# Convolutions, token shift, row and column WKV attention, and feed-forward

A Trainium2 kernel in raw Bass, and a series of changes to it. Each change is traced through the code, then its result is given.

The kernel runs pointwise and banded depthwise convolutions, a layer-normed shift, WKV attention and a feed-forward stage one after another, passing tensors through DRAM. In `attention`, PE projects k, v and r into PSUM banks, ACT evacuates them, and Pool and DVE process each tile in 7 row units and 7 column units while ACT supplies the exponentials and logarithms. A finished image then goes through `project_out` on PE into two alternating banks `o_ps`, `add_residual` on DVE into `Y`, `squares` on ACT for the norm sums, and `store` on SP, which reloads `Y` for the next image. Images have 28 columns in 14 pairs and 7 groups, and counted semaphores (`out_ps_ready`, `tok_done`, `sq_done`, `y_loaded`, `stored`) order these engines.

## The inputs

The reference program's inputs, by name, type and shape:

~~~text
x: float32 [16, 192, 56, 56]
L0_conv_pw_w: float32 [192, 192]
L0_conv_pw_g: float32 [192]
L0_conv_pw_b: float32 [192]
L0_conv_pw_m: float32 [192]
L0_conv_pw_v: float32 [192]
L0_conv_dwk_w: float32 [192, 1, 13, 13]
L0_conv_dwk_g: float32 [192]
L0_conv_dwk_b: float32 [192]
L0_conv_dwk_m: float32 [192]
L0_conv_dwk_v: float32 [192]
L0_conv_dw1_w: float32 [192]
L0_conv_dw1_g: float32 [192]
L0_conv_dw1_b: float32 [192]
L0_conv_dw1_m: float32 [192]
L0_conv_dw1_v: float32 [192]
L1_conv_ln1_g: float32 [192]
L1_conv_ln1_b: float32 [192]
L1_conv_ln2_g: float32 [192]
L1_conv_ln2_b: float32 [192]
L1_conv_gamma1: float32 [192]
L1_conv_gamma2: float32 [192]
L1_conv_att_alpha: float32 [4]
L1_conv_att_w1: float32 [192, 1, 1, 1]
L1_conv_att_w3: float32 [192, 1, 3, 3]
L1_conv_att_w5: float32 [192, 1, 5, 5]
L1_conv_att_wk: float32 [192, 192]
L1_conv_att_wv: float32 [192, 192]
L1_conv_att_wr: float32 [192, 192]
L1_conv_att_wo: float32 [192, 192]
L1_conv_sp_decay: float32 [2, 192]
L1_conv_sp_first: float32 [2, 192]
L1_conv_ffn_alpha: float32 [4]
L1_conv_ffn_w1: float32 [192, 1, 1, 1]
L1_conv_ffn_w3: float32 [192, 1, 3, 3]
L1_conv_ffn_w5: float32 [192, 1, 5, 5]
L1_conv_ffn_wk: float32 [768, 192]
L1_conv_ffn_wv: float32 [192, 768]
L1_conv_ffn_wr: float32 [192, 192]
~~~

## The kernel

This version passes the check below. Parts that the changes do not touch are left out, as marked.

~~~python
from contextlib import ExitStack
import concourse.bass as bass
from concourse import mybir
F32 = mybir.dt.float32
F32R = mybir.dt.float32r
ALU = mybir.AluOpType
ACT = mybir.ActivationFunctionType
AX_X = mybir.AxisListType.X
C = 192
W = 56
HW = W * W
CT = 96
KT = C // CT
HID = 4 * C
HT = HID // 128
G = 8
NG = C // G
PJ = W // 2
K13, K5, K3 = 13, 5, 3
PITCH = 62
PXC = 2 * W
PXP = PITCH + W
JC = 4
NCH = PJ // JC
TC = JC * PXC
NQ = NCH
UNITS = 2 * NQ
ROWS_AT = [3, 5, 6, 8, 9, 11, 12]
RESIDUAL_AT = [5, 7, 8, 10, 11, 12, 13]
RING = 4
QT = HW // NQ
QW = W // NQ
LN_EPS = 1e-5
BN_EPS = 1e-5
NEG = -1e30
VEC = ["pw_v", "dwk_v", "dw1_v", "pw_g", "dwk_g", "dw1_g", "pw_b", "dwk_b", "dw1_b",
       "pw_m", "dwk_m", "dw1_m", "dw1_w", "ln1_g", "ln1_b", "ln2_g", "ln2_b", "gamma1", "gamma2",
       "dec0", "dec1", "first0", "first1"]
NV = len(VEC)
V = {n: i for i, n in enumerate(VEC)}
# ... lines 41 to 46 left out
def dram(t, offset, pattern):
    return bass.AP(t.tensor, offset, pattern)
def taps_view(ap, k, centre):
    return free(ap, [[PITCH, k], [1, k]], centre - (k // 2) * (PITCH + 1))
def rounded(ap):
    return ap.bitcast(F32R)
# ... lines 53 to 57 left out
class Mem:
    def __init__(self, nc, ctx):
        self.nc, self.ctx = nc, ctx
    def sb(self, name, shape, dt=F32):
        return self.ctx.enter_context(self.nc.sbuf_tensor(name, shape, dt))
    def ps(self, name, shape=(128, 512)):
        return self.ctx.enter_context(self.nc.psum_tensor(name, list(shape), F32))
    def sem(self, name):
        return self.ctx.enter_context(self.nc.semaphore(name))
# ... lines 67 to 72 left out
def band_blocks(ap, count):
    return free(ap, [[PITCH, count], [1, W]])
def blocks(ap):
    return ap.rearrange("p (n w) -> p n w", w=W)
# ... lines 77 to 80 left out
def by_group(t):
    return t[:, :, :].rearrange("p (g c) j -> p g (c j)", g=NG)
def prepare(nc, ins, keep, wpw, shift_pw, f13_d, f5a_d, f5f_d, sa_d, sf_d, bias_d):
    with ExitStack() as ctx:
# ... lines 85 to 142 left out
        def _(dve):
            done = [0]
            def link(ins_):
                done[0] += 1
                ins_.then_inc(step, 1)
                dve.wait_ge(step, done[0])
            link(dve.memset(f13[:, :, :], 0.0))
            link(dve.memset(f5[:, :, :, :], 0.0))
# ... lines 151 to 154 left out
            dve.scalar_tensor_tensor(uw[:, :, :], rates[:, :, 2:4], 1.0 / HW,
                                     keep.decay[:, :, :], ALU.mult, ALU.add).then_inc(var_ready, 1)
            dve.wait_ge(root, 2)
            link(dve.reciprocal(sd[:, :, :], sd[:, :, :]))
# ... lines 159 to 207 left out
        def _(act):
            act.wait_ge(var_ready, 2)
            act.activation(sd[:, :, :], sd[:, :, :], ACT.Sqrt).then_inc(root, 1)
            act.activation(cd[:, :, :], cd[:, :, :], ACT.Sqrt).then_inc(root, 1)
            act.wait_ge(var_ready, 3)
            act.activation(keep.bonus[:, :, :], uw[:, :, :], ACT.Exp).then_inc(expo, 1)
            act.wait_ge(step, folds[0])
            act.dma_start(f13_d.rearrange("(k p) n -> p k n", p=CT), f13[:, :, :]).then_inc(stored, 16)
            act.dma_start(f5a_d.rearrange("(k p) n -> p k n", p=CT), f5[:, 0]).then_inc(stored, 16)
            act.dma_start(f5f_d.rearrange("(k p) n -> p k n", p=CT), f5[:, 1]).then_inc(stored, 16)
            act.dma_start(sa_d.rearrange("(k p) n -> p k n", p=CT), edge[:, 0]).then_inc(stored, 16)
            act.dma_start(sf_d.rearrange("(k p) n -> p k n", p=CT), edge[:, 1]).then_inc(stored, 16)
            act.dma_start(bias_d, sd[0:1, 0, :]).then_inc(stored, 16)
            act.wait_ge(stored, 96)
def pointwise(nc, B, x, wpw, shift_pw, xpw_d):
    with ExitStack() as ctx:
# ... lines 224 to 226 left out
        NB = 7
# ... lines 228 to 232 left out
        PAIRS = PJ // 2
# ... lines 234 to 238 left out
        def _(sp):
            load(sp, 0, 0)
            load(sp, 1, 1)
            with sp.Fori(0, B // 2 - 1) as i:
                for u in range(2):
                    sp.wait_ge(ps_ready, (i * 2 + u + 1) * PAIRS)
                    load(sp, i * 2 + (u + 2), u)
        @block.tensor
        def _(pe):
            with pe.Fori(0, B // 2) as i:
                for u in range(2):
                    pe.wait_ge(loaded[u], i * 16 + 16)
                    for jp in range(PAIRS):
                        pe.wait_ge(ps_free, i * (2 * PAIRS) + (u * PAIRS + jp + 1))
                        bank = ps[jp % NB]
                        for q in range(2):
                            j = 2 * jp + q
                            for k in range(KT):
                                mm = pe.matmul(bank[0:PXC, q * C:(q + 1) * C],
                                               xin[u][:, k, j * PXC:(j + 1) * PXC], wpw[:, k, :],
                                               start=(k == 0), stop=(k == KT - 1))
                        mm.then_inc(ps_ready, 1)
        @block.vector
        def _(dve):
            dve.sem_inc(ps_free, NB)
            with dve.Fori(0, B // 2) as i:
                for u in range(2):
                    dve.wait_ge(stored[u], i * 16 + 16)
                    for jp in range(PAIRS):
                        dve.wait_ge(ps_ready, i * (2 * PAIRS) + (u * PAIRS + jp + 1))
                        dve.tensor_tensor(
                            xp[u][:, :, 2 * jp:2 * jp + 2],
                            ps[jp % NB][0:PXC, 0:2 * C].rearrange("p (q c) -> p c q", q=2),
                            free(shift_pw[0:PXC, :], [[1, C], [0, 2]]), ALU.add).then_inc(ps_free, 1)
        @block.scalar
        def _(act):
            for u in range(2):
                act.sem_inc(stored[u], 16)
            with act.Fori(0, B // 2) as i:
                for u in range(2):
                    act.wait_ge(ps_free, i * (2 * PAIRS) + ((u + 1) * PAIRS + NB))
                    act.dma_start(pair_batch(xpw_d, B, i * 2 + u),
                                  by_group(xp[u])
                                  ).then_inc(stored[u], 16)
            for u in range(2):
                act.wait_ge(stored[u], 16 * (B // 2 + 1))
def depthwise(nc, B, name, src, k, f_d, dst, bias_d, stats):
    dmax, centre, length, cols = band(k)
    BLOCKS = 2 * (2 * dmax + 1)
    N = B * PJ
    assert N <= 512
    with ExitStack() as ctx:
# ... lines 291 to 295 left out
        SLOTS = 4
# ... lines 297 to 317 left out
        BASE = 2 * G
        def channel(i, n):
            group = n // G
            return group % 2, n % G, i * (2 * G) + (n + 1), i + (group // 2 + 1)
# ... lines 322 to 348 left out
        def _(pe):
            pe.sem_inc(conv_done, BASE)
            with pe.Fori(0, NG // 2) as i:
                for n in range(2 * G):
                    u, cc, number, _ = channel(i, n)
                    pe.wait_ge(band_split, number)
                    pe.wait_ge(in_split, number)
                    pe.wait_ge(ps_free, number)
                    order = [0] + [s * d for d in range(1, dmax + 1) for s in (1, -1)]
                    for d in order:
                        lo, hi = max(0, -d), min(PJ, PJ - d)
                        at = PXC * (dmax - d)
                        mm = split_matmul(pe, ps[cc][0:PXC, lo * B:hi * B],
                                          [x[:, at:at + PXC] for x in wp[n % SLOTS]],
                                          [flat(x)[:, (lo + d) * B:(hi + d) * B] for x in zp[n % SLOTS]],
                                          d == 0, d == order[-1])
                    mm.then_inc(conv_done, 1)
        @block.gpsimd
        def _(pool):
            for u in range(2):
                for margin in (slice(0, PITCH), slice(cols - W, cols)):
                    pool.memset(wt[u][:, :, margin], 0.0).then_inc(zeroed, 1)
            with pool.Fori(0, NG // 2) as i:
                for n in range(2 * G):
                    u, cc, _, _ = channel(i, n)
                    p = wp[n % SLOTS]
                    pool.wait_ge(rounded_done, i * (4 * G) + (2 * n + 1))
                    pool.tensor_tensor(rounded(blocks(p[1][:, :])), band_blocks(wt[u][:, cc, :], BLOCKS),
                                       blocks(p[0][:, :]), ALU.subtract).then_inc(band_split, 1)
                    p = zp[n % SLOTS]
                    pool.wait_ge(rounded_done, i * (4 * G) + (2 * n + 2))
                    pool.tensor_tensor(rounded(p[1][:, :, :]), by_pair(raw[u][:, :, cc, :]), p[0][:, :, :],
                                       ALU.subtract).then_inc(in_split, 1)
        @block.vector
        def _(dve):
            s1, s2 = [by_image(s[:, :]) for s in stats]
            dve.memset(s1, 0.0).then_inc(cleared, 1)
            dve.memset(s2, 0.0).then_inc(cleared, 1)
            dve.wait_ge(cleared, 2)
            dve.sem_inc(summed, G + 1)
            dve.sem_inc(squared, G + 1)
            dve.sem_inc(squares_summed, 1)
            with dve.Fori(0, NG // 2) as i:
                for n in range(2 * G):
                    u, cc, number, _ = channel(i, n)
                    o = out[u][:, :, cc, :]
                    dve.wait_ge(ps_free, number + G)
                    dve.wait_ge(squares_summed, number)
                    dve.tensor_mul(sq[:, :, :], o, o).then_inc(squared, 1)
                    dve.wait_ge(summed, number + G)
                    dve.tensor_add(s1, s1, o).then_inc(summed, 1)
                    dve.wait_ge(squared, number + (G + 1))
                    dve.tensor_add(s2, s2, sq[:, :, :]).then_inc(squares_summed, 1)
        @block.scalar
        def _(act):
            act.sem_inc(ps_free, G)
            for u in range(2):
                act.sem_inc(stored[u], 16)
            def round_parts(i, n):
                u, cc, number, loads = channel(i, n)
                act.wait_ge(conv_done, i * (2 * G) + (n + 1 + BASE - SLOTS))
                if cc == 0:
                    act.wait_ge(w_loaded[u], loads * 32)
                    act.wait_ge(in_loaded[u], loads * 32)
                act.activation(rounded(blocks(wp[n % SLOTS][0][:, :])), band_blocks(wt[u][:, cc, :], BLOCKS), ACT.Copy
                               ).then_inc(rounded_done, 1)
                act.activation(rounded(zp[n % SLOTS][0][:, :, :]), by_pair(raw[u][:, :, cc, :]), ACT.Copy
                               ).then_inc(rounded_done, 1)
            def groups(i, last):
                for n in range(2 * G):
                    u, cc, _, _ = channel(i, n)
                    if n + AHEAD < 2 * G or not last:
                        round_parts(i, n + AHEAD)
                    if cc == 0:
                        act.wait_ge(stored[u], i * 16 + 16)
                        act.wait_ge(squared, i * (2 * G) + (G * u + 1))
                        act.wait_ge(summed, i * (2 * G) + (G * u + 1))
                    act.wait_ge(conv_done, i * (2 * G) + (BASE + n + 1))
                    act.activation(out[u][:, :, cc, :], ps[cc][0:PXC, 0:N].rearrange("p (j b) -> p b j", b=B), ACT.Gelu,
                                   bias=col[u][:, cc:cc + 1]).then_inc(ps_free, 1)
                    if cc == G - 1:
                        act.wait_ge(ps_free, i * (2 * G) + (G * (u + 2)))
                        act.dma_start(pair_group(dst, B, i * 2 + u),
                                      out[u][:, :, :, :].rearrange("p b c j -> p (b c j)")).then_inc(stored[u], 16)
            AHEAD = 3
# ... lines 434 to 440 left out
def omni(nc, B, name, src, f_d, s_d, ones, dst, rs, ms):
    dmax, _, length, cols = band(K5)
    BLOCKS = 2 * (2 * dmax + 1)
    N = B * PJ
    ROWS = PXC + 1
    assert N <= 512
    with ExitStack() as ctx:
# ... lines 448 to 452 left out
        SLOTS = 4
        wp = [[m.sb(f"{name}_band{s}_part{n}", [ROWS, BLOCKS * W]) for n in range(2)] for s in range(SLOTS)]
        zp = [[m.sb(f"{name}_in{s}_part{n}", [ROWS, B, 1 + PJ + 1]) for n in range(2)] for s in range(SLOTS)]
        NB = 4
# ... lines 457 to 475 left out
        H = G // 2
        BASE = 2 * G
        W_LOADS, IN_LOADS = 48, 16
# ... lines 479 to 481 left out
        def channel(i, n):
            group = n // G
            return group % 2, n % G, i * (2 * G) + (n + 1), i + (group // 2 + 1)
# ... lines 485 to 511 left out
        def _(pe):
            pe.sem_inc(conv_done, BASE)
            with pe.Fori(0, NG // 2) as i:
                for n in range(2 * G):
                    _, _, number, _ = channel(i, n)
                    pe.wait_ge(band_split, number)
                    pe.wait_ge(in_split, number)
                    pe.wait_ge(ps_free, number)
                    order = [0] + [s * d for d in range(1, dmax + 1) for s in (1, -1)]
                    for d in order:
                        at = PXC * (dmax + d)
                        mm = split_matmul(pe, by_image(ps[n % NB][0:PXC, 0:N]),
                                          [x[:, at:at + PXC] for x in wp[n % SLOTS]],
                                          [x[:, :, 1 + d:1 + d + PJ] for x in zp[n % SLOTS]],
                                          d == 0, d == order[-1])
                    mm.then_inc(conv_done, 1)
        @block.gpsimd
        def _(pool):
            for u in range(2):
                for margin in (slice(0, PITCH), slice(cols - W, cols)):
                    pool.memset(wt[u][0:PXC, :, margin], 0.0).then_inc(zeroed, 1)
            for s in range(SLOTS):
                for x in zp[s]:
                    pool.memset(x[:, :, :], 0.0).then_inc(padded, 1)
            pool.wait_ge(padded, 2 * SLOTS)
            with pool.Fori(0, NG // 2) as i:
                for n in range(2 * G):
                    u, cc, number, _ = channel(i, n)
                    pool.wait_ge(in_high, number)
                    p = zp[n % SLOTS]
                    pool.tensor_tensor(rounded(inner(p[1])), z[u][:, :, cc, :], inner(p[0]), ALU.subtract
                                       ).then_inc(in_split, 1)
        @block.vector
        def _(dve):
# ... lines 546 to 548 left out
            def scale(i, g, half):
                u, _, number, loads = channel(i, g * G)
                part = slice(half * H, (half + 1) * H)
                if half == 0:
                    dve.wait_ge(in_loaded[u], loads * IN_LOADS)
                    dve.wait_ge(conv_done, number + (G - 1))
                dve.tensor_mul(z[u][0:PXC, :, part, :], raw[u][:, :, part, :], of_table(rs_ps)).then_inc(scaled, 1)
            def centre_(i, g, half):
                v = z[g % 2][0:PXC, :, half * H:(half + 1) * H, :]
# ... lines 558 to 565 left out
            def groups(i, last):
                for n in range(2 * G):
                    cc = n % G
                    rest_of_band(i, n)
                    if cc >= H and (n // G == 0 or not last):
                        (scale, centre_)[(cc - H) // 2](i, n // G + 1, cc % 2)
# ... lines 572 to 578 left out
        def _(act):
# ... lines 580 to 582 left out
            act.wait_ge(ones_loaded, 32)
            act.wait_ge(padded, 2 * SLOTS)
            def round_parts(i, n):
                u, cc, number, loads = channel(i, n)
                act.wait_ge(conv_done, i * (2 * G) + (n + 1 + BASE - SLOTS))
                if cc == 0:
                    act.wait_ge(w_loaded[u], loads * W_LOADS)
# ... lines 590 to 594 left out
            def groups(i, last):
                for n in range(2 * G):
                    u, cc, _, _ = channel(i, n)
                    if n + AHEAD < 2 * G or not last:
                        round_parts(i, n + AHEAD)
                    if cc == 0:
                        act.wait_ge(stored[u], i * 16 + 16)
                    act.wait_ge(conv_done, i * (2 * G) + (BASE + n + 1))
                    act.activation(out[u][:, :, cc, :], by_image(ps[n % NB][0:PXC, 0:N]), ACT.Copy
                                   ).then_inc(ps_free, 1)
                    if cc == G - 1:
                        act.wait_ge(ps_free, i * (2 * G) + (G * (u + 1) + NB))
                        act.dma_start(pair_group(dst, B, i * 2 + u),
                                      out[u][:, :, :, :].rearrange("p b c j -> p (b c j)")).then_inc(stored[u], 16)
            AHEAD = 3
# ... lines 610 to 614 left out
            for u in range(2):
                act.wait_ge(stored[u], 16 * (NG // 2 + 1))
def norm_scales(nc, name, s1, s2, s1_d=None, s2_d=None, kept_d=None):
    with ExitStack() as ctx:
        m = Mem(nc, ctx)
# ... lines 620 to 628 left out
        def _(sp):
            if s1_d is not None:
                sp.dma_start(s1[:, :], s1_d).then_inc(loaded, 16)
                sp.dma_start(s2[:, :], s2_d).then_inc(loaded, 16)
            if kept_d is not None:
                sp.dma_start(kept_d, s1[:, :]).then_inc(kept, 16)
                sp.wait_ge(kept, 16)
        @block.vector
        def _(dve):
            if s1_d is not None:
                dve.wait_ge(loaded, 32)
            dve.tensor_scalar_mul(mean[:, :], s1[:, :], 1.0 / C).then_inc(step, 1)
            dve.wait_ge(step, 1)
            dve.tensor_mul(t[:, :], mean[:, :], mean[:, :]).then_inc(step, 1)
            dve.wait_ge(step, 2)
            dve.scalar_tensor_tensor(s2[:, :], s2[:, :], 1.0 / C, t[:, :], ALU.mult, ALU.subtract
                                     ).then_inc(step, 1)
            dve.wait_ge(step, 3)
            dve.tensor_scalar(s2[:, :], s2[:, :], 0.0, LN_EPS, ALU.max, ALU.add).then_inc(var_ready, 1)
            dve.wait_ge(root, 1)
            dve.reciprocal(s2[:, :], s2[:, :]).then_inc(step, 1)
            dve.wait_ge(step, 4)
            if kept_d is not None:
                dve.wait_ge(kept, 16)
            dve.tensor_mul(s1[:, :], mean[:, :], s2[:, :]).then_inc(step, 1)
        @block.scalar
        def _(act):
            act.wait_ge(var_ready, 1)
            act.activation(s2[:, :], s2[:, :], ACT.Sqrt).then_inc(root, 1)
def turned(bank, rows):
    return free(bank[0:rows, :], [[PXC, JC], [-1, PXC]], PXC - 1)
def by_pixel(ap):
    return ap.rearrange("p (j r w) -> p j r w", j=JC, r=2)
def attention(nc, B, keep, mix_d, y_d, sy_d, tok_d, s1_d, s2_d):
    LOW, END = 128, C - 128
    TILES = 3 * (B // 2)
    XR = NCH + 2
    CY = C + 1
    with ExitStack() as ctx:
# ... lines 668 to 670 left out
        Y = m.sb("residual_pairs", [PXC, CY, PJ])
# ... lines 672 to 692 left out
        O = [m.sb(f"run_max{u}", [128, 1 + QT]) for u in range(RING)]
        AX = [m.sb(f"decay_exponent{u}", [128, QT]) for u in range(2)]
        A = [m.ps(f"decay_factor{u}") for u in range(2)]
        E = [m.sb(f"input_factor{u}", [128, QT]) for u in range(RING)]
        EV = [m.sb(f"input_times_v{u}", [128, QT]) for u in range(2)]
        PQ = m.ps("sums_state", (128, 2, 512))
        Q, P = PQ[:, 0, 0:QT], PQ[:, 1, 0:QT]
# ... lines 700 to 717 left out
        block = ctx.enter_context(nc.Block())
        def need(eng, sem, value):
            if value > 0:
                eng.wait_ge(sem, value)
        columns_at = [p for p in range(UNITS) if p not in ROWS_AT]
        class Unit:
            def __init__(self, n, step, rows, q, position):
                self.n, self.step, self.rows, self.q, self.position = n, step, rows, q, position
                self.tile = step if rows else step - 1
# ... lines 727 to 731 left out
            def count(self, before=0):
                return self.n + 1 - before
# ... lines 734 to 759 left out
        def bank(e):
            return zu_ps[e % 2]
        def low_slot(image, t):
            return (NCH * image + t) % XR
        def finished(step):
            pair, kind = divmod(step - 3, 3)
            return 2 * pair + kind if step >= 3 and kind < 2 else None
        def group_at(step, position):
            if step == TILES:
                return position - 1 if position > 0 else None
            return RESIDUAL_AT.index(position) if position in RESIDUAL_AT else None
        def part_of(t, unit):
            if unit.rows:
                return t[:, unit.tile % 2, unit.q * QT:(unit.q + 1) * QT].rearrange("p (a b) -> p a b", b=W)
            by_column = t[:, unit.tile % 2, :].rearrange("p (r w) -> p w r", r=W)
            return by_column[:, unit.q * QW:(unit.q + 1) * QW, :]
        def grid(t):
            return t[:, 0:QT].rearrange("p (a b) -> p a b", b=W)
        @block.sync
        def _(sp):
            row = B * G * PJ
            LG, EG = LOW // G, END // G
            def groups(t, b, first, count):
                return dram(t, b * G * PJ + first * PXC * row, [[row, PXC], [PXC * row, count], [1, G * PJ]])
            def in_groups(t, count):
                return t.rearrange("p (g c) j -> p g (c j)", g=count)
            def load_low(image):
                sp.dma_start(in_groups(X0[:, :, :], LG), groups(mix_d, image, 0, LG)).then_inc(x_loaded, 16)
            def load_ends(pair):
                for n in range(2):
                    sp.dma_start(in_groups(X2[:, n * END:(n + 1) * END, :], EG), groups(mix_d, 2 * pair + n, LG, EG)
                                 ).then_inc(ends_loaded, 16)
            def load_y(image):
                sp.dma_start(in_groups(Y[:, 0:C, :], NG), groups(y_d, image, 0, NG)).then_inc(y_loaded, 16)
                sp.dma_start(Y[:, C, :], dram(sy_d, image * PJ, [[B * PJ, PXC], [1, PJ]])).then_inc(y_loaded, 16)
            def store(image):
                sp.wait_ge(sq_done, PJ * (image + 1))
                sp.dma_start(groups(tok_d, image, 0, NG), in_groups(Y[:, 0:C, :], NG)).then_inc(stored, 16)
                for d, t in ((s1_d, Y[:, C, :]), (s2_d, s2[:, :])):
                    sp.dma_start(dram(d, image * PJ, [[B * PJ, PXC], [1, PJ]]), t).then_inc(stored, 16)
                sp.wait_ge(stored, 48 * (image + 1))
                if image + 1 < B:
                    load_y(image + 1)
            load_low(0)
            load_ends(0)
            load_y(0)
            for step in range(TILES + 2):
                pair, kind = divmod(step, 3)
                if step < TILES and kind < 2 and 2 * pair + kind + 1 < B:
                    sp.wait_ge(bank_ready, entry["turn", step, NCH - 1, turns(step) - 1] + 1)
                    load_low(2 * pair + kind + 1)
                    if kind == 0 and 2 * pair + 2 < B:
                        load_ends(pair + 1)
                if finished(step) is not None:
                    store(finished(step))
        @block.tensor
        def _(pe):
# ... lines 817 to 824 left out
            def project(step, t):
                pair, kind = divmod(step, 3)
                low = [x_low[:, low_slot(2 * pair + n, t), :] for n in range(2)]
                for o in range(3):
# ... lines 829 to 833 left out
                            pe.matmul(to[n * END:(n + 1) * END, 0:TC], keep.w_low[:, o, LOW:C], low[n],
                                      start=True, stop=False)
                    else:
                        pe.matmul(to[:, 0:TC], keep.w_low[:, o, 0:LOW], low[kind // 2], start=True, stop=False)
                    part = (0, 2, 1)[kind]
                    pe.matmul(to[:, 0:TC], keep.w_end[:, o, part * 128:(part + 1) * 128], x_end[:, t, :],
                              start=False, stop=True).then_inc(bank_ready, 1)
            def project_out(image, group):
                pair, n = divmod(image, 2)
                att = [rS[:, tile % 4, :] for tile in (3 * pair + 2 * n, 3 * pair + 1)]
                if group == 0:
                    pe.wait_ge(g_done, 3 * pair + 2 + n)
                for jp in (2 * group, 2 * group + 1):
                    need(pe, tok_done, image * (PJ // 2) + jp - 1)
                    for q in range(2):
                        j = 2 * jp + q
                        to = o_ps[jp % 2][0:PXC, q * CY:(q + 1) * CY]
                        pe.matmul(to, att[0][:, PXC * j:PXC * (j + 1)], keep.wo[:, 0, :], start=True, stop=False)
                        mm = pe.matmul(to, att[1][:, PXC * j:PXC * (j + 1)], keep.wo[:, 1 + n, :],
                                       start=False, stop=True)
                    mm.then_inc(out_ps_ready, 1)
            for step in range(TILES + 2):
                done = finished(step)
                if step < TILES:
                    pair, kind = divmod(step, 3)
                    if kind < 2:
                        pe.wait_ge(x_loaded, 16 * (2 * pair + kind + 1))
                    if kind == 0:
                        pe.wait_ge(ends_loaded, 32 * (pair + 1))
                    for t in range(2):
                        turn(step, t)
                    for t in range(NCH):
# ... lines 866 to 877 left out
        def _(act):
            def mix(step, t, half):
                if t >= NCH or half >= turns(step):
                    return
                e = entry["turn", step, t, half]
                pair, kind = divmod(step, 3)
                to = (x_low[:, low_slot(2 * pair + kind, t), :], x_end[:, t, :])[half]
                act.wait_ge(bank_ready, e + 1)
                act.activation(to, turned(bank(e), 128), ACT.Copy).then_inc(bank_read, 1)
            def evacuate(step, t, o):
                if t == 0 and o == 0:
                    need(act, g_done, step - 1)
                e = entry["project", step, t, o]
                act.wait_ge(bank_ready, e + 1)
                to = (kS[:, step % 2, :], vS[:, step % 2, :], rS[:, step % 4, :])[o]
                act.activation(to[:, TC * t:TC * (t + 1)], bank(e)[:, 0:TC], ACT.Copy).then_inc(bank_read, 1)
            def receptance(step):
                act.wait_ge(bank_read, entry["project", step, NCH - 1, 2] + 1)
                act.activation(rS[:, step % 4, :], rS[:, step % 4, :], ACT.Sigmoid).then_inc(sr_done, 1)
                act.preload_act_table_set("natural_log_exp_and_others")
# ... lines 898 to 900 left out
            def decay_factor(unit):
                act.wait_ge(a_arg, unit.count())
                need(act, p_done, unit.count(2))
                act.activation(A[unit.slot % 2][:, 0:QT], AX[unit.slot % 2][:, :], ACT.Exp, bias=unit.decay
                               ).then_inc(a_exp, 1)
            def log(unit):
                e = E[unit.slot][:, :]
                act.wait_ge(d_done, unit.count())
                act.activation(e, e, ACT.Ln).then_inc(ln_done, 1)
            def invert(unit):
                e = E[unit.slot][:, :]
                act.wait_ge(ln_done, unit.count())
                act.activation(e, e, ACT.Exp, scale=-1.0).then_inc(rec_done, 1)
            def column_k(unit):
                if unit is None or unit.rows:
                    return
                if unit.q == 0:
                    act.wait_ge(bank_read, entry["project", unit.tile, NCH - 1, 0] + 1)
                need(act, wkv_done, unit.count(RING))
                act.activation(grid(E[unit.slot]), part_of(kS, unit), ACT.Copy).then_inc(kt_done, 1)
            def squares(image, group):
                for j in range(JC * group, JC * (group + 1)):
                    act.wait_ge(tok_done, image * (PJ // 2) + j // 2 + 1)
                    need(act, sq_done, image * PJ + j)
                    act.activation(junk[:, :], Y[:, 0:C, j], ACT.Square, accum_out=s2[:, j:j + 1]
                                   ).then_inc(sq_done, 1)
            for step in range(TILES + 1):
                done = finished(step)
                rows = step < TILES
                if rows:
                    for half in range(2):
                        mix(step, 0, half)
                if step == 0:
                    for half in range(2):
                        mix(step, 1, half)
                    for t in range(2):
                        for o in range(3):
                            evacuate(step, t, o)
# ... lines 939 to 942 left out
                for unit in steps[step]:
                    after, second = near(unit, 1), near(unit, 2)
                    t = second.q if second is not None and second.rows and second.step == step else None
                    column_k(second)
                    if t is not None:
                        evacuate(step, t, 0)
                    if after is not None:
                        input_factor(after)
                    if t is not None:
                        evacuate(step, t, 1)
                    if after is not None:
                        decay_factor(after)
                    if t is not None:
                        evacuate(step, t, 2)
                    log(unit)
                    if t is not None:
                        mix(step, t + 2, 0)
                    invert(unit)
                    if t is not None:
                        mix(step, t + 2, 1)
                    if rows and step and unit.position == 0:
                        for half in range(2):
                            mix(step, 1, half)
                    if rows and unit.position == UNITS - 3:
                        receptance(step)
                    if done is not None:
                        group = group_at(step, unit.position - 1)
                        if group is not None:
                            squares(done, group)
                if done is not None:
                    if step == TILES:
                        squares(done, NCH - 2)
                    squares(done, NCH - 1)
            for group in range(NCH):
                squares(B - 1, group)
        @block.gpsimd
        def _(pool):
            def exponents(unit):
                need(pool, wkv_done, unit.count(RING))
                pool.wait_ge(o_done, unit.count())
                o, e = O[unit.slot], E[unit.slot]
                k = kS[:, unit.tile % 2, unit.q * QT:(unit.q + 1) * QT] if unit.rows else e[:, :]
                pool.tensor_tensor(e[:, :], k, o[:, 1:1 + QT], ALU.subtract).then_inc(e_arg, 1)
                pool.wait_ge(carry_done, unit.count())
# ... lines 987 to 989 left out
            def weigh(unit):
# ... lines 991 to 993 left out
                else:
                    pool.wait_ge(wkv_done, max(unit.count(2), unit_of[unit.tile, True, NQ - 1].count()))
                pool.wait_ge(e_exp, unit.count())
                pool.tensor_tensor(grid(EV[unit.slot % 2]), grid(E[unit.slot]), part_of(vS, unit), ALU.mult
# ... lines 998 to 1016 left out
        def _(dve):
            dve.tensor_copy(decay_ps, keep.decay[:, :, :].rearrange("p k n -> p (k n)")).then_inc(decay_kept, 1)
            dve.wait_ge(decay_kept, 1)
            def run_max(unit):
                if unit.rows:
                    dve.wait_ge(bank_read, entry["project", unit.tile, unit.q, 0] + 1)
                    k = kS[:, unit.tile % 2, unit.q * QT:(unit.q + 1) * QT]
                else:
                    dve.wait_ge(kt_done, unit.tile * NQ + unit.q + 1)
                    k = E[unit.slot][:, :]
                o = O[unit.slot]
                if unit.q == 0:
                    dve.memset(o[:, 0:1], NEG).then_inc(carry_done, 1)
                    start = NEG
                else:
                    former = unit_of[unit.tile, unit.rows, unit.q - 1]
                    dve.wait_ge(o_done, former.count())
                    start = O[former.slot][:, QT:QT + 1]
                    dve.tensor_copy(o[:, 0:1], start).then_inc(carry_done, 1)
                dve.tensor_tensor_scan(o[:, 1:1 + QT], free(unit.decay_ps, [[0, QT]]), k, start,
                                       ALU.add, ALU.max).then_inc(o_done, 1)
            def scan(unit, n, state, added):
                start = last[unit_of[unit.tile, unit.rows, unit.q - 1].slot][:, n:n + 1] if unit.q else 0.0
# ... lines 1040 to 1053 left out
                dve.scalar_tensor_tensor(e, e, unit.bonus, Q, ALU.mult, ALU.add
                                         ).then_inc(d_done, 1)
                dve.wait_ge(p_done, unit.count())
                dve.scalar_tensor_tensor(ev, ev, unit.bonus, P, ALU.mult, ALU.add
                                         ).then_inc(n_done, 1)
                dve.tensor_copy(last[unit.slot][:, :], PQ[:, :, QT - 1]).then_inc(kept, 1)
            def gate(tile):
                r = rS[:, tile % 4, :]
                dve.wait_ge(sr_done, tile + 1)
                dve.wait_ge(wkv_done, unit_of[tile, False, NQ - 1].count())
                dve.tensor_tensor(r, vS[:, tile % 2, :], r, ALU.mult).then_inc(g_done, 1)
            def add_residual(image, group):
                if group == 0:
                    dve.wait_ge(y_loaded, 32 * (image + 1))
                for jp in (2 * group, 2 * group + 1):
                    dve.wait_ge(out_ps_ready, image * (PJ // 2) + jp + 1)
                    y = Y[:, :, 2 * jp:2 * jp + 2]
                    dve.tensor_tensor(y, o_ps[jp % 2][0:PXC, 0:2 * CY].rearrange("p (q c) -> p c q", q=2), y, ALU.add
                                      ).then_inc(tok_done, 1)
            for n in range(2):
                run_max(line[n])
            for step in range(TILES + 1):
                done = finished(step)
                for unit in steps[step]:
                    if unit.position == 1 and step > 1:
                        gate(step - 2)
                    sums(unit)
                    outputs(unit)
                    if near(unit, 2) is not None:
                        run_max(near(unit, 2))
                    if done is not None:
# ... lines 1085 to 1091 left out
def feed_forward(nc, B, ins, keep, mix_d, tok_d, out):
    C0, C1 = 128, C - 128
    with ExitStack() as ctx:
        m = Mem(nc, ctx)
        X = [m.sb(f"ffn_mix{u}", [PXC, C, PJ]) for u in range(2)]
        T = [m.sb(f"ffn_tok{u}", [PXC, C, PJ]) for u in range(2)]
# ... lines 1098 to 1103 left out
        WIDE = C + C
# ... lines 1105 to 1110 left out
        KW = 3
# ... lines 1112 to 1148 left out
        CH = 2 * NCH
        W_LOADS = 128
# ... lines 1151 to 1155 left out
        def _(pe):
# ... lines 1157 to 1176 left out
            def images(i, last):
                for n in range(CH):
# ... lines 1179 to 1186 left out
                    product(bank[0:C1], wr_parts[0][:, HI1], lo[:, :], False)
                    product(bank, wr_parts[1][:, HI_LO], x1[n % 2][:, :], False, True).then_inc(r_end_ready, 1)
                    for h in range(HT):
                        if h == 1:
# ... lines 1191 to 1208 left out
                    for h in range(HT):
                        pe.wait_ge(kl_ready, i * (CH * HT) + (HT * n + h + 1 + KW))
                        product(bank[0:C1], wv_parts[:, h, HI1], k_lo[:, h, :], False)
                    product(bank, wv_parts[:, HT - 1, HI_LO], k_hi[:, HT - 1, :], False, True).then_inc(v_ready, 1)
                    pe.wait_ge(gv_done, i * (CH * 2) + (2 * n + 4))
                    first = v_ps[0][0:C0, 0:TC]
                    for h in range(HT):
                        product(first, wv_parts[:, h, HI], k_hi[:, h, :], h == 0)
                        product(first, wv_parts[:, h, HI], k_lo[:, h, :], False)
                        mm = product(first, wv_parts[:, h, LO], k_hi[:, h, :], False, h == HT - 1)
                    mm.then_inc(v_ready, 1)
            pe.wait_ge(x_loaded[0], 16)
            turn(0, 0, X, z_ps, xl_ready, zt_ready)
# ... lines 1222 to 1225 left out
        def _(act):
            act.sem_inc(v_ready, 4)
            act.sem_inc(g_ready, 2)
            act.wait_ge(w_loaded, W_LOADS)
            act.activation(rounded(wk_hi[0][:, :]), wk[0][:, :], ACT.Copy).then_inc(w_high, 1)
            act.activation(rounded(wk_hi[1][:, :]), wk[1][:, :], ACT.Copy).then_inc(w_high, 1)
            act.activation(rounded(wr_parts[0][:, 0:C]), wr[0][:, :], ACT.Copy).then_inc(w_high, 1)
            act.activation(rounded(wr_parts[1][:, 0:C]), wr[1][:, :], ACT.Copy).then_inc(w_high, 1)
            act.wait_ge(w_folded, HT)
            act.activation(rounded(wv_parts[:, :, 0:C]), wv[:, :, :], ACT.Copy).then_inc(w_high, 1)
            def high_of_mix(i, n):
                act.wait_ge(zt_ready, i * (CH * 2) + (2 * n + 1))
                act.activation(rounded(x0[n % 2][0][:, :]), turned(z_ps[0], C0), ACT.Copy).then_inc(xh_ready, 1)
                act.wait_ge(zt_ready, i * (CH * 2) + (2 * n + 2))
                act.activation(rounded(x1[n % 2][0:C1, :]), turned(z_ps[1], C1), ACT.Copy).then_inc(xh_ready, 1)
            def images(i, last):
                for n in range(CH):
# ... lines 1243 to 1245 left out
                    act.wait_ge(r_end_ready, i * CH + (n + 1))
                    act.activation(r_rest[:, :], v_ps[1][C1:2 * C1, 0:TC], ACT.Copy).then_inc(r_rest_ready, 1)
                    act.wait_ge(r_summed, i * CH + (n + 1))
                    act.activation(sg[n % 2][1][:, :], v_ps[1][0:C1, 0:TC], ACT.Sigmoid).then_inc(g_ready, 1)
                    act.wait_ge(v_ready, i * (CH * 2) + (2 * n + 2))
                    for h in range(HT):
                        act.wait_ge(relu_done, i * (CH * HT) + (HT * n + h + 1 + HT))
                        act.activation(whole[h % KW][:, :], whole[h % KW][:, :], ACT.Square).then_inc(kk_ready, 1)
                        act.wait_ge(kk_ready, i * (CH * HT) + (HT * n + h + 1))
                        act.activation(rounded(kk[n % 2][0][:, h, :]), whole[h % KW][:, :], ACT.Copy
# ... lines 1256 to 1259 left out
                    act.wait_ge(v_summed, i * CH + (n + 1))
                    act.activation(v_rest[:, :], v_ps[1][C1:2 * C1, 0:TC], ACT.Copy).then_inc(v_rest_ready, 1)
            high_of_mix(0, 0)
            with act.Fori(0, B // 2 - 1) as i:
# ... lines 1264 to 1292 left out
        def _(dve):
# ... lines 1294 to 1298 left out
            for to, of in ((end[:, C:C + C1], end[:, C0:C]), (end[:, LO], end[:, HI]),
                           (wk_lo[1][C1:128, :], wk_hi[1][C1:128, :])):
                dve.tensor_tensor(rounded(to), of, of, ALU.subtract).then_inc(w_split, 1)
            dve.sem_inc(relu_done, HT)
            dve.sem_inc(gv_done, 4)
# ... lines 1304 to 1308 left out
            def rest_of_mix(i, n):
                hi, lo = x0[n % 2]
                end = x1[n % 2]
                dve.wait_ge(xh_ready, i * (CH * 2) + (2 * n + 1))
                dve.tensor_tensor(rounded(lo[:, :]), turned(z_ps[0], C0), hi[:, :], ALU.subtract).then_inc(xl_ready, 1)
                dve.wait_ge(xh_ready, i * (CH * 2) + (2 * n + 2))
                dve.tensor_tensor(rounded(end[C1:2 * C1, :]), turned(z_ps[1], C1), end[0:C1, :], ALU.subtract
                                  ).then_inc(xl_ready, 1)
            def images(i, last):
                for n in range(CH):
# ... lines 1319 to 1331 left out
                    for done, c, bank in ((0, 1, end), (1, 0, v_ps[0][0:C0, 0:TC])):
                        dve.wait_ge(v_ready, i * (CH * 2) + (2 * n + done + 1 + 4))
                        dve.wait_ge(g_ready, i * (CH * 2) + (2 * n + 2 + 2))
                        dve.wait_ge(res_done, i * (CH * 2) + (2 * n + done + 1))
                        dve.tensor_mul(gv[c][:, :], bank, sg[n % 2][c][:, :]).then_inc(gv_done, 1)
                        dve.wait_ge(stored[n % 2], i * (32 * NCH) + 32 * (n // 2 + 1))
# ... lines 1338 to 1383 left out
def build(nc, B, ins, out, debug=None):
    scratch = lambda name, shape: (debug or {}).get(name) or nc.dram_tensor(name, shape, F32).ap()
# ... lines 1386 to 1463 left out
def kernel(**inputs):
# ... lines 1465 to 1467 left out
    B = arrays["x"].shape[0]
    nc = bacc.Bacc("TRN2", target_bir_lowering=False, num_devices=1)
    ins = {n: nc.dram_tensor(n, a.shape, mybir.dt.from_np(a.dtype), kind="ExternalInput").ap()
           for n, a in arrays.items()}
    out = nc.dram_tensor("out", [B, C, W, W], F32, kind="ExternalOutput").ap()
# ... lines 1473 to 1475 left out
~~~

## The check

Each version is built for the chip and then run in the instruction-level simulator with its race detector on. The run must end, and the outputs must be finite and agree with the reference within bounds. A version can fail by a data race (a PSUM bank conflict among them), a semaphore race, a deadlock, NaN or inf, wrong values, a read of memory that it has not written, or a refusal by the build. The simulator fills memory that was never written with NaN and refuses most reads of bytes that still belong to an earlier tile.

## Change 1, to the kernel above

~~~diff
--- before.py
+++ after.py
@@ -794,6 +794,7 @@
                 sp.dma_start(Y[:, C, :], dram(sy_d, image * PJ, [[B * PJ, PXC], [1, PJ]])).then_inc(y_loaded, 16)
             def store(image):
                 sp.wait_ge(sq_done, PJ * (image + 1))
+                sp.wait_ge(tok_done, (PJ // 2) * (image + 1))
                 sp.dma_start(groups(tok_d, image, 0, NG), in_groups(Y[:, 0:C, :], NG)).then_inc(stored, 16)
                 for d, t in ((s1_d, Y[:, C, :]), (s2_d, s2[:, :])):
                     sp.dma_start(dram(d, image * PJ, [[B * PJ, PXC], [1, PJ]]), t).then_inc(stored, 16)
@@ -843,14 +844,18 @@
                 att = [rS[:, tile % 4, :] for tile in (3 * pair + 2 * n, 3 * pair + 1)]
                 if group == 0:
                     pe.wait_ge(g_done, 3 * pair + 2 + n)
+                if group == 0:
+                    pe.wait_ge(y_loaded, 32 * (image + 1))
                 for jp in (2 * group, 2 * group + 1):
                     need(pe, tok_done, image * (PJ // 2) + jp - 1)
+                    need(pe, sq_done, image * PJ + 2 * (jp - 1))
                     for q in range(2):
                         j = 2 * jp + q
                         to = o_ps[jp % 2][0:PXC, q * CY:(q + 1) * CY]
                         pe.matmul(to, att[0][:, PXC * j:PXC * (j + 1)], keep.wo[:, 0, :], start=True, stop=False)
-                        mm = pe.matmul(to, att[1][:, PXC * j:PXC * (j + 1)], keep.wo[:, 1 + n, :],
-                                       start=False, stop=True)
+                        pe.matmul(to, att[1][:, PXC * j:PXC * (j + 1)], keep.wo[:, 1 + n, :],
+                                  start=False, stop=False)
+                        mm = pe.matmul(to, keep.ident[0:PXC, 0:PXC], Y[:, :, j], start=False, stop=True)
                     mm.then_inc(out_ps_ready, 1)
             for step in range(TILES + 2):
                 done = finished(step)
@@ -920,10 +925,11 @@
                 act.activation(grid(E[unit.slot]), part_of(kS, unit), ACT.Copy).then_inc(kt_done, 1)
             def squares(image, group):
                 for j in range(JC * group, JC * (group + 1)):
-                    act.wait_ge(tok_done, image * (PJ // 2) + j // 2 + 1)
+                    jp, q = divmod(j, 2)
+                    act.wait_ge(out_ps_ready, image * (PJ // 2) + jp + 1)
                     need(act, sq_done, image * PJ + j)
-                    act.activation(junk[:, :], Y[:, 0:C, j], ACT.Square, accum_out=s2[:, j:j + 1]
-                                   ).then_inc(sq_done, 1)
+                    act.activation(junk[:, :], o_ps[jp % 2][0:PXC, q * CY:q * CY + C], ACT.Square,
+                                   accum_out=s2[:, j:j + 1]).then_inc(sq_done, 1)
             for step in range(TILES + 1):
                 done = finished(step)
                 rows = step < TILES
@@ -966,12 +972,10 @@
                     if rows and unit.position == UNITS - 3:
                         receptance(step)
                     if done is not None:
-                        group = group_at(step, unit.position - 1)
+                        group = group_at(step, unit.position)
                         if group is not None:
                             squares(done, group)
-                if done is not None:
-                    if step == TILES:
-                        squares(done, NCH - 2)
+                if step == TILES:
                     squares(done, NCH - 1)
             for group in range(NCH):
                 squares(B - 1, group)
@@ -1063,13 +1067,11 @@
                 dve.wait_ge(wkv_done, unit_of[tile, False, NQ - 1].count())
                 dve.tensor_tensor(r, vS[:, tile % 2, :], r, ALU.mult).then_inc(g_done, 1)
             def add_residual(image, group):
-                if group == 0:
-                    dve.wait_ge(y_loaded, 32 * (image + 1))
                 for jp in (2 * group, 2 * group + 1):
                     dve.wait_ge(out_ps_ready, image * (PJ // 2) + jp + 1)
                     y = Y[:, :, 2 * jp:2 * jp + 2]
-                    dve.tensor_tensor(y, o_ps[jp % 2][0:PXC, 0:2 * CY].rearrange("p (q c) -> p c q", q=2), y, ALU.add
-                                      ).then_inc(tok_done, 1)
+                    dve.tensor_copy(y, o_ps[jp % 2][0:PXC, 0:2 * CY].rearrange("p (q c) -> p c q", q=2)
+                                    ).then_inc(tok_done, 1)
             for n in range(2):
                 run_max(line[n])
             for step in range(TILES + 1):
~~~

The change adds the residual into `o_ps` by an identity matmul on `Y`, makes `add_residual` a copy, and has `squares` read `o_ps` on `out_ps_ready`, one position earlier. Two things are to be checked: whether the reads of one `o_ps` bank by `squares` and by `add_residual` are kept apart in time, and whether each `squares` call waits only for `project_out` work that needs no later ACT instruction.

`add_residual` waits for `out_ps_ready` at `image * (PJ // 2) + jp + 1` and then reads `o_ps[jp % 2]` on partitions 0 to 111. `squares` now waits for the same semaphore at the same value and reads the same `o_ps[jp % 2]` on the same partitions. For image 0 and jp = 0 both waits pass at 1, on one increment by PE. The removed wait on `tok_done`, which `add_residual` raises when it finishes, was what put DVE's read first; `need(act, sq_done, image * PJ + j)` only orders ACT after itself. The Trainium skill's page on PSUM states that two engines on one bank and quadrant collide, reads against reads included.

For the second place, PE takes pair jp after `need(pe, sq_done, image * PJ + 2 * (jp - 1))`. Within group g the larger count is 4g, the squares of earlier groups, which ACT has already issued, so this wait closes no circle. That wait guards PE's rewriting of the bank and leaves the two readers unordered: ACT and DVE can read `o_ps[0]` at the same time.

Verdict: it fails with a data race.

Result: the version failed with a data race.

~~~text
PsumBankConflict: PSUM bank conflict (core 0): Activation READ(out_ps0) and the earlier DVE READ(out_ps0) both use PSUM bank 2, partitions 0-31, and nothing orders them: the earlier instruction is DVE instruction #1458 and engine Activation is only synchronized with DVE instructions through #1453. Two engines may not access one 2048-byte PSUM bank within the same 32-partition quadrant at the same time, reads included and whether or not their bytes overlap (here partitions 0-111 on DVE and 0-111 on Activation): the bank is one single-ported RAM per partition and the hardware does not arbitrate. On trn2 the NEFF runs to completion and NRT reports TRAINIUM_NC_ERROR_TYPE_PSUM_COLLISION (NRT_EXEC_COMPLETED_WITH_ERR, code 1004), a colliding read can return corrupted data and a colliding Activation or DVE write is mostly dropped; measured for every pairing of a PE write, an Activation read or write and a DVE read or write in one block, clean across quadrants and across banks. Order the two with a semaphore wait, or put them on different banks. (neuron-cc's scheduler fences such pairs, in a pass concourse does not run; Tile serializes the accesses to each PSUM bank.)
[cut]
~~~

## Change 2, to the kernel above

~~~diff
--- before.py
+++ after.py
@@ -794,6 +794,7 @@
                 sp.dma_start(Y[:, C, :], dram(sy_d, image * PJ, [[B * PJ, PXC], [1, PJ]])).then_inc(y_loaded, 16)
             def store(image):
                 sp.wait_ge(sq_done, PJ * (image + 1))
+                sp.wait_ge(tok_done, (PJ // 2) * (image + 1))
                 sp.dma_start(groups(tok_d, image, 0, NG), in_groups(Y[:, 0:C, :], NG)).then_inc(stored, 16)
                 for d, t in ((s1_d, Y[:, C, :]), (s2_d, s2[:, :])):
                     sp.dma_start(dram(d, image * PJ, [[B * PJ, PXC], [1, PJ]]), t).then_inc(stored, 16)
@@ -843,14 +844,18 @@
                 att = [rS[:, tile % 4, :] for tile in (3 * pair + 2 * n, 3 * pair + 1)]
                 if group == 0:
                     pe.wait_ge(g_done, 3 * pair + 2 + n)
+                if group == 0:
+                    pe.wait_ge(y_loaded, 32 * (image + 1))
                 for jp in (2 * group, 2 * group + 1):
                     need(pe, tok_done, image * (PJ // 2) + jp - 1)
+                    need(pe, sq_done, image * PJ + 2 * (jp - 1))
                     for q in range(2):
                         j = 2 * jp + q
                         to = o_ps[jp % 2][0:PXC, q * CY:(q + 1) * CY]
                         pe.matmul(to, att[0][:, PXC * j:PXC * (j + 1)], keep.wo[:, 0, :], start=True, stop=False)
-                        mm = pe.matmul(to, att[1][:, PXC * j:PXC * (j + 1)], keep.wo[:, 1 + n, :],
-                                       start=False, stop=True)
+                        pe.matmul(to, att[1][:, PXC * j:PXC * (j + 1)], keep.wo[:, 1 + n, :],
+                                  start=False, stop=False)
+                        mm = pe.matmul(to, keep.ident[0:PXC, 0:PXC], Y[:, :, j], start=False, stop=True)
                     mm.then_inc(out_ps_ready, 1)
             for step in range(TILES + 2):
                 done = finished(step)
@@ -954,6 +959,10 @@
                         decay_factor(after)
                     if t is not None:
                         evacuate(step, t, 2)
+                    if done is not None:
+                        group = group_at(step, unit.position - 1)
+                        if group is not None:
+                            squares(done, group)
                     log(unit)
                     if t is not None:
                         mix(step, t + 2, 0)
@@ -965,10 +974,6 @@
                             mix(step, 1, half)
                     if rows and unit.position == UNITS - 3:
                         receptance(step)
-                    if done is not None:
-                        group = group_at(step, unit.position - 1)
-                        if group is not None:
-                            squares(done, group)
                 if done is not None:
                     if step == TILES:
                         squares(done, NCH - 2)
@@ -1063,13 +1068,11 @@
                 dve.wait_ge(wkv_done, unit_of[tile, False, NQ - 1].count())
                 dve.tensor_tensor(r, vS[:, tile % 2, :], r, ALU.mult).then_inc(g_done, 1)
             def add_residual(image, group):
-                if group == 0:
-                    dve.wait_ge(y_loaded, 32 * (image + 1))
                 for jp in (2 * group, 2 * group + 1):
                     dve.wait_ge(out_ps_ready, image * (PJ // 2) + jp + 1)
                     y = Y[:, :, 2 * jp:2 * jp + 2]
-                    dve.tensor_tensor(y, o_ps[jp % 2][0:PXC, 0:2 * CY].rearrange("p (q c) -> p c q", q=2), y, ALU.add
-                                      ).then_inc(tok_done, 1)
+                    dve.tensor_copy(y, o_ps[jp % 2][0:PXC, 0:2 * CY].rearrange("p (q c) -> p c q", q=2)
+                                    ).then_inc(tok_done, 1)
             for n in range(2):
                 run_max(line[n])
             for step in range(TILES + 1):
~~~

The change moves the residual add into `project_out` as an identity matmul on `Y`, makes `add_residual` a copy, and calls `squares` before `log(unit)`. Two things are to be checked: whether PE reads each `Y[:, :, j]` after `load_y` has landed and before `add_residual` overwrites it, and whether PE's new `sq_done` wait can always be met in the order ACT now issues `squares`.

`load_y` raises `y_loaded` by 32 per image, and `load_y(image + 1)` is issued only after `stored` reaches `48 * (image + 1)`. PE waits for `32 * (image + 1)` at group 0, so both DMAs have landed before its first read of `Y[:, :, j]`. `add_residual` writes columns 2jp and 2jp + 1 after `out_ps_ready` counts pair jp. That increment sits on the second column's identity matmul, and the Trainium skill's TensorE page says matmuls complete in program order, so both reads precede the write. `dve.tensor_copy` adds nothing, so the residual enters once.

For pair jp PE needs 2 * (jp - 1) squares of the image; within group g that is at most 4g, groups 0 to g - 1. `squares(image, g)` needs `tok_done` for pairs 2g and 2g + 1, hence PE's group g. ACT issues groups in rising order, so what PE needs stands ahead of that wait. The call now precedes `log(unit)` but keeps `unit.position - 1`: its group belongs to the former position, whose `log` and `invert` are already issued.

Verdict: it passes the check.

Result: the version passed the check.

## Change 3, on top of change 2

~~~diff
--- before.py
+++ after.py
@@ -925,10 +925,11 @@
                 act.activation(grid(E[unit.slot]), part_of(kS, unit), ACT.Copy).then_inc(kt_done, 1)
             def squares(image, group):
                 for j in range(JC * group, JC * (group + 1)):
-                    act.wait_ge(tok_done, image * (PJ // 2) + j // 2 + 1)
+                    jp, q = divmod(j, 2)
+                    act.wait_ge(tok_done, image * (PJ // 2) + jp + 1)
                     need(act, sq_done, image * PJ + j)
-                    act.activation(junk[:, :], Y[:, 0:C, j], ACT.Square, accum_out=s2[:, j:j + 1]
-                                   ).then_inc(sq_done, 1)
+                    act.activation(junk[:, :], o_ps[jp % 2][0:PXC, q * CY:q * CY + C], ACT.Square,
+                                   accum_out=s2[:, j:j + 1]).then_inc(sq_done, 1)
             for step in range(TILES + 1):
                 done = finished(step)
                 rows = step < TILES
@@ -1068,6 +1069,8 @@
                 dve.wait_ge(wkv_done, unit_of[tile, False, NQ - 1].count())
                 dve.tensor_tensor(r, vS[:, tile % 2, :], r, ALU.mult).then_inc(g_done, 1)
             def add_residual(image, group):
+                if group == 0:
+                    dve.wait_ge(y_loaded, 32 * (image + 1))
                 for jp in (2 * group, 2 * group + 1):
                     dve.wait_ge(out_ps_ready, image * (PJ // 2) + jp + 1)
                     y = Y[:, :, 2 * jp:2 * jp + 2]
~~~

The change makes `squares` read its input from `o_ps` instead of `Y`, still after `tok_done`, and has `add_residual` wait for `y_loaded` at group 0. Two things are to be checked: whether PE's `sq_done` wait keeps each `o_ps` bank from being rewritten until `squares` has read it, and whether the `tok_done` wait keeps ACT's read of a bank apart from `add_residual`'s read.

Pair jp occupies `o_ps[jp % 2]`, whose former owner is pair jp - 2. Before writing pair jp, PE waits for `sq_done` at `image * PJ + 2 * (jp - 1)`. Pair jp - 2 ends at column 2jp - 3, so 2jp - 2 squares cover it, and `need(act, sq_done, image * PJ + j)` makes the count a prefix of the columns. For jp = 0 and 1 the counts are 26 and 28 of the previous image, its pairs 12 and 13; 14 pairs per image keep the two banks alternating. Each bank therefore stays until both its columns are squared.

`add_residual` raises `tok_done` when its copy of pair jp has finished, and `squares` waits for `image * (PJ // 2) + jp + 1` before it reads. DVE next reads that bank for pair jp + 2, after `out_ps_ready`, which PE raises only past the `sq_done` wait covering pair jp. The two reads are apart in both directions. The slice `q * CY:q * CY + C` holds the 192 channels that were copied to column j. DVE's `y_loaded` count is the one PE itself awaits at group 0.

Verdict: it passes the check.

Result: the version passed the check.

## Change 4, on top of change 3

~~~diff
--- before.py
+++ after.py
@@ -975,6 +975,10 @@
                             mix(step, 1, half)
                     if rows and unit.position == UNITS - 3:
                         receptance(step)
+                    if done is not None:
+                        group = group_at(step, unit.position - 1)
+                        if group is not None:
+                            squares(done, group)
                 if done is not None:
                     if step == TILES:
                         squares(done, NCH - 2)
@@ -1069,8 +1073,6 @@
                 dve.wait_ge(wkv_done, unit_of[tile, False, NQ - 1].count())
                 dve.tensor_tensor(r, vS[:, tile % 2, :], r, ALU.mult).then_inc(g_done, 1)
             def add_residual(image, group):
-                if group == 0:
-                    dve.wait_ge(y_loaded, 32 * (image + 1))
                 for jp in (2 * group, 2 * group + 1):
                     dve.wait_ge(out_ps_ready, image * (PJ // 2) + jp + 1)
                     y = Y[:, :, 2 * jp:2 * jp + 2]
~~~

The change adds a `squares` call after `receptance` in ACT's unit loop and removes the `y_loaded` wait from `add_residual`. Two things are to be checked: whether `sq_done` rises exactly once per column `j`, as the waits in `project_out` and `store` count it, and whether `add_residual`'s write to `Y` stays ordered after `load_y` through `out_ps_ready`.

The version it starts from calls `squares(done, group)` ahead of `log(unit)`. The diff calls it again after `receptance`, in the same unit and with the same `group_at(step, unit.position - 1)`. In an image finished at a step before `TILES`, groups 0 to 5 then raise `sq_done` by 8 each instead of 4, so it counts 52 where `PJ` is 28.

In image 0, PE's pair 2 needs `tok_done` at 1 and `sq_done` at 2, both met once the first call has squared columns 0 and 1. PE may then write columns 4 and 5 into `o_ps[0]`. The second call for group 0 reads `o_ps[0]` again for j = 0: its `tok_done` wait at 1 has long passed, and `need` with value 0 waits for nothing. No line orders this read against PE's write of pair 2, and the Trainium skill's PSUM page counts a TensorE write against a ScalarE read as a collision.

At the second place, PE awaits `y_loaded` at group 0 and then raises `out_ps_ready`, so `add_residual` still writes after `load_y`. The repeated read is a race.

Verdict: it fails with a data race.

Result: the version failed with a data race.

~~~text
PsumBankConflict: PSUM bank conflict (core 0): Activation READ(out_ps0) and the earlier PE WRITE(out_ps0) both use PSUM bank 2, partitions 0-31, and nothing orders them: the earlier instruction is PE instruction #6977 and engine Activation is only synchronized with PE instructions through #6971. Two engines may not access one 2048-byte PSUM bank within the same 32-partition quadrant at the same time, reads included and whether or not their bytes overlap (here partitions 0-111 on PE and 0-111 on Activation): the bank is one single-ported RAM per partition and the hardware does not arbitrate. On trn2 the NEFF runs to completion and NRT reports TRAINIUM_NC_ERROR_TYPE_PSUM_COLLISION (NRT_EXEC_COMPLETED_WITH_ERR, code 1004), a colliding read can return corrupted data and a colliding Activation or DVE write is mostly dropped; measured for every pairing of a PE write, an Activation read or write and a DVE read or write in one block, clean across quadrants and across banks. Order the two with a semaphore wait, or put them on different banks. (neuron-cc's scheduler fences such pairs, in a pass concourse does not run; Tile serializes the accesses to each PSUM bank.)
[cut]
~~~

## Change 5, on top of change 3

~~~diff
--- before.py
+++ after.py
@@ -794,7 +794,6 @@
                 sp.dma_start(Y[:, C, :], dram(sy_d, image * PJ, [[B * PJ, PXC], [1, PJ]])).then_inc(y_loaded, 16)
             def store(image):
                 sp.wait_ge(sq_done, PJ * (image + 1))
-                sp.wait_ge(tok_done, (PJ // 2) * (image + 1))
                 sp.dma_start(groups(tok_d, image, 0, NG), in_groups(Y[:, 0:C, :], NG)).then_inc(stored, 16)
                 for d, t in ((s1_d, Y[:, C, :]), (s2_d, s2[:, :])):
                     sp.dma_start(dram(d, image * PJ, [[B * PJ, PXC], [1, PJ]]), t).then_inc(stored, 16)
@@ -1069,8 +1068,6 @@
                 dve.wait_ge(wkv_done, unit_of[tile, False, NQ - 1].count())
                 dve.tensor_tensor(r, vS[:, tile % 2, :], r, ALU.mult).then_inc(g_done, 1)
             def add_residual(image, group):
-                if group == 0:
-                    dve.wait_ge(y_loaded, 32 * (image + 1))
                 for jp in (2 * group, 2 * group + 1):
                     dve.wait_ge(out_ps_ready, image * (PJ // 2) + jp + 1)
                     y = Y[:, :, 2 * jp:2 * jp + 2]
~~~

The change removes the `tok_done` wait from `store` and the `y_loaded` wait from `add_residual`. Two things are to be checked: whether `sq_done` at `PJ * (image + 1)` implies that every `add_residual` copy into `Y` for that image has finished, and whether `out_ps_ready` orders those copies after the DMAs of `load_y`.

`squares` handles column j only after `tok_done` reaches `image * (PJ // 2) + jp + 1`, and raises `sq_done` once when it finishes. Seven groups of `JC` = 4 columns give 28 increments per image, and `need(act, sq_done, image * PJ + j)` keeps them in column order. The last column, j = 27, belongs to jp = 13 and waits for `tok_done` at 14 * (image + 1), that is, for all 14 copies of the image. When `store` sees `sq_done` at `PJ * (image + 1)`, `Y` is therefore complete, and the removed wait asked for nothing more.

`load_y` raises `y_loaded` to `32 * (image + 1)`, and PE waits for that at group 0 before any identity matmul reads `Y`. Those matmuls end each pair and raise `out_ps_ready`, which `add_residual` awaits at `image * (PJ // 2) + jp + 1`. Each copy into `Y` thus follows both DMAs by way of PE. The next load cannot come early either: `load_y(image + 1)` is issued after `sp.wait_ge(stored, 48 * (image + 1))`, when the stores have read `Y` and `s2`.

Verdict: it passes the check.

Result: the version passed the check.
